# A change to a kernel

A Trainium2 kernel in raw Bass. Each change is traced through the code before it is run; then its result is given, and at the end why.

## The inputs

The reference program's inputs, by name, type and shape:

~~~text
x: float32 [32, 128, 128]
cond_1024: float32 [32, 128]
L0_cond_W: float32 [128, 256]
L0_cond_b: float32 [128]
L0_cond_alpha: float32 [128]
L0_attn_Wq: float32 [128, 128]
L0_attn_bq: float32 [128]
L0_attn_Wk: float32 [128, 128]
L0_attn_bk: float32 [128]
L0_attn_Wv: float32 [128, 128]
L0_attn_bv: float32 [128]
L0_attn_Wo: float32 [128, 128]
L0_attn_bo: float32 [128]
L0_attn_rel_k_emb: float32 [257, 8]
L0_attn_rel_v_emb: float32 [257, 8]
L0_cond2_Wx: float32 [128, 128]
L0_cond2_Wh: float32 [128, 128]
L0_cond2_b: float32 [128]
L0_ffn_router_w: float32 [8, 128]
L0_ffn_expert_w1: float32 [8, 512, 128]
L0_ffn_expert_b1: float32 [8, 512]
L0_ffn_expert_w2: float32 [8, 128, 512]
L0_ffn_expert_b2: float32 [8, 128]
~~~

## The kernel

This version passes the check below. Parts that the changes do not touch are left out, as marked.

~~~python
from contextlib import ExitStack
import concourse.bass as bass
from concourse import mybir
F32 = mybir.dt.float32
U32 = mybir.dt.uint32
I32 = mybir.dt.int32
ALU = mybir.AluOpType
ACT = mybir.ActivationFunctionType
AX = mybir.AxisListType
P = 128
B = 32
T = 128
D = 128
H = 16
DH = D // H
QUAD = 4
NHG = H // QUAD
BANK = 512
E = 8
FF = 512
FC = FF // P
TC = BANK // B
NCH = T // TC
JT = BANK // P
GB = 4
NG = B // GB
N = B * T
NT = N // P
CAP = N + P
NS = 71
NULL = NS - 2 * N // P
MT = NT + 1
REL = 2 * T - 1
LOWEST = -3.0e38
def build(nc, a):
    with ExitStack() as ctx:
        def sb(name, shape, dt=F32):
            return ctx.enter_context(nc.sbuf_tensor(name, shape, dt))
        def sem(name):
            return ctx.enter_context(nc.semaphore(name))
        s2_dram = nc.dram_tensor("s2_scratch", (H * B, T, T), F32).ap()
# ... lines 42 to 54 left out
        OT = q_all[:].rearrange("p b t -> p (b t)").rearrange("p (t b) -> p t b", b=B)
        xT = k_all[:].rearrange("p b t -> p (b t)").rearrange("p (t b) -> p t b", b=B)
        TOT = hs[:].rearrange("p t b -> p (t b)").rearrange("p (b h d) -> p b h d", h=H, d=DH)
        att = ctx.enter_context(ExitStack())
        def sba(name, shape, dt=F32):
            return att.enter_context(nc.sbuf_tensor(name, shape, dt))
        KB = [sba(f"KB{i}", [P, QUAD, QUAD, T]) for i in range(2)]
        HH = H // 2
        RING = 4
# ... lines 64 to 67 left out
        def sbs(name, shape, dt=F32):
            return scan.enter_context(nc.sbuf_tensor(name, shape, dt))
# ... lines 70 to 75 left out
        RK = sbs("RK", [P, REL])
        QD = [sbs(f"QD{i}", [P, QUAD, QUAD, B]) for i in range(3)]
        SETS = 4
        stage = [sbs(f"s2stage{i}", [P, NHG, QUAD, T]) for i in range(SETS)]
        banks = ctx.enter_context(nc.psum_tensor("banks", [P, 8 * BANK], F32))
        ps = [banks[:, i * BANK:(i + 1) * BANK] for i in range(8)]
# ... lines 82 to 109 left out
        VG = B // 4
        parts = ((0, 1), (1, 3), (3, 4))
        PARTS = len(parts)
        NQ = T // QUAD
        LATE = 9
        def state(t):
            return hs[:, t, :] if t >= 0 else h0[:]
        def relk_window(j, t):
            return RK[32 * j:32 * j + 32, T - 1 - t:2 * T - 1 - t]
        def load_keys(sp, g):
            for h in range(QUAD):
                sp.dma_start(KB[g % 2][h::QUAD, h], k_all[h::QUAD, 4 * g:4 * g + 4, :]).then_inc(s_kb[g % 2], 16)
        s2_in = s2_dram.rearrange("(h p r) q k -> q h p r k", h=H, r=2)
        def load_relative(sp, U):
            b, half = U // 2, U % 2
            src = s2_in[:, b % H:b % H + 1, half * HH:(half + 1) * HH, b // H:b // H + 1, :]
            sp.dma_start(s2t[U % RING][:], src.rearrange("q a p r k -> q (a p r) k")).then_inc(s_s2l[U % RING], 16)
        def values(pe, g, bank):
            for j in range(4):
                mm = pe.matmul(ps[bank][:, j * D:(j + 1) * D], hs[:, :, 4 * g + j], wv[:], start=True, stop=True)
            mm.then_inc(s_vps, 1)
        def copy_values(dve, g, bank):
            dve.wait_ge(s_vps, g + 1)
            dve.tensor_tensor(V9[:, 4 * g:4 * g + 4, :, 0:DH], ps[bank][:].rearrange("p (b h d) -> p b h d", b=4, d=DH),
                              bv_bc[:].rearrange("p (h d) -> p h d", d=DH).unsqueeze(1).broadcast_to([P, 4, H, DH]),
                              ALU.add).then_inc(s_vf, 1)
        def quad(G):
            return slice(QUAD * G, QUAD * G + QUAD)
        with nc.Block() as block:
# ... lines 139 to 171 left out
            def _(pe):
                pe.wait_ge(s_scan_in, 16 * 4)
                def column_products(bank, lo, hi, w, moving, first, last):
                    for c in range(QUAD):
                        at = slice(32 * c, 32 * c + 32)
                        mm = pe.matmul(ps[bank][at, lo:hi], w[:, at], moving, start=first, stop=last,
                                       tile_position=(0, 32 * c), skip_group_check=True)
                    return mm
                def project(w, bank, G):
                    return column_products(bank, 0, QUAD * B, w, hs[:, quad(G), :], True, True)
                def input_sums(G):
                    if G == 0 or G == QUAD:
                        pe.wait_ge(s_x[G // QUAD], 16)
                    column_products(G % 2, 0, QUAD * B, wz, xT1[:, quad(G), :], True, False)
                def query_sums(G):
                    if G == 0:
                        pe.wait_ge(s_att_in, 16 * 4)
                    else:
                        pe.wait_ge(s_qf, G)
                    project(wq, 2, G).then_inc(s_qps, 1)
                def key_sums(G):
                    if G:
                        pe.wait_ge(s_kf, G)
                    project(wk, 3, G).then_inc(s_kps, 1)
# ... lines 196 to 211 left out
                for t in range(T):
                    SG, k = t // QUAD, t % QUAD
                    G = SG - 2
# ... lines 215 to 250 left out
                def copy_keys(G):
                    act.wait_ge(s_kps, G + 1)
                    act.activation(k_all[:, :, quad(G)].rearrange("p b t -> p t b"),
                                   ps[3][:, 0:QUAD * B].rearrange("p (t b) -> p t b", b=B), ACT.Identity,
                                   bias=cols[:, 3:4]).then_inc(s_kf, 1)
# ... lines 256 to 267 left out
                def copy_last(G):
                    act.wait_ge(s_s2, G + 1)
                    act.wait_ge(s_s2w[G % SETS], 16 * (G // SETS))
                    for j in (2, 3):
                        op = act.activation(stage[G % SETS][:, j].rearrange("p q k -> p (q k)"), ps[4 + j][:], ACT.Copy)
                    op.then_inc(s_s2e, 1)
# ... lines 274 to 283 left out
            def _(dve):
                dve.wait_ge(s_scan_in, 16 * 4)
                dve.tensor_scalar(leak[:], cols[:, 1:2], -1.0, 1.0, ALU.mult, ALU.add).then_inc(s_leak, 1)
                def copy_queries(G):
                    sums = ps[2][:, 0:QUAD * B].rearrange("p (t b) -> p t b", b=B)
                    dve.wait_ge(s_qps, G + 1)
                    dve.tensor_scalar(q_all[:, :, quad(G)].rearrange("p b t -> p t b"), sums, cols[:, 2:3], None,
                                      ALU.add).then_inc(s_qf, 1)
                def copy_scores(G, x):
                    if x == 0:
                        dve.wait_ge(s_s2, G + 1)
                        if G >= SETS:
                            dve.wait_ge(s_s2w[G % SETS], 16 * (G // SETS))
                    lo, hi = parts[x]
                    dve.tensor_copy(stage[G % SETS][:, lo:hi].rearrange("p g q k -> p (g q k)"),
                                    banks[:, (4 + lo) * BANK:(4 + hi) * BANK]).then_inc(s_s2c, 1)
                for t in range(T):
                    SG, k = t // QUAD, t % QUAD
                    G = SG - 2
# ... lines 303 to 333 left out
                dve.tensor_copy(wf[:], ps[2][:, 0:D])
                dve.tensor_tensor(bias2[:], ps[2][:, D:D + 1], cols[:, 5:6], ALU.add).then_inc(s_wfc, 1)
            @block.gpsimd
            def _(pool):
# ... lines 338 to 341 left out
                def block_queries(G):
                    pool.wait_ge(s_qf, G + 1)
                    if G >= 3:
                        pool.wait_ge(s_s2, G - 2)
                    for h in range(QUAD if G < NQ - 1 else 2):
                        t = QUAD * (G + 1) + 1 + h // 2
                        if h % 2 == 0 and t < T:
                            pool.wait_ge(s_pre, t + 1)
                        op = pool.tensor_scalar(QD[G % 3][:, :, h, :], q_all[:, :, quad(G)].rearrange("p b t -> p t b"),
                                                mask[:, h:h + 1], None, ALU.mult)
                    op.then_inc(s_qd, 1)
# ... lines 353 to 355 left out
        def column_products(pe, bank, lo, hi, w, moving, first=True, last=True):
            for c in range(QUAD):
                at = slice(32 * c, 32 * c + 32)
                mm = pe.matmul(ps[bank][at, lo:hi], w[:, at], moving, start=first, stop=last,
                               tile_position=(0, 32 * c), skip_group_check=True)
            return mm
        def inputs_of_scan2(pe, m, w, columns, lo, n, first):
            return column_products(pe, m % 2, lo * B, (lo + n) * B, w,
                                   columns[:, m * TC + lo:m * TC + lo + n, :], first and lo == 0, False)
        with ExitStack() as st4:
            def sb4(name, shape, dt=F32):
                return st4.enter_context(nc.sbuf_tensor(name, shape, dt))
            UG = 2 * GB
            NU = NG * UG
            LEAD = 3
            PAIRS = B // 2
            QL = 32
            QJ = T // QL
            JOBS = 4
            JOB_AT = (1, 2, 3, 4)
            PIECE_AT = (5, 6, 8, 9)
            LAST_PIECE_AT = (5, 6, 7, 7)
            QPJ = QL // JOBS
            GBH = GB * H
            PT = [sb4(f"PT{i}", [P, GBH // 2, T // 2 + 1, 2, 2]) for i in range(2)]
# ... lines 381 to 411 left out
            def relative_jobs(S, odd):
                g, s = S // UG, S % UG
                return 0 if g < 1 else 2 * (min(g, NG) - 1) + (sum(x % 2 == odd and x < s for x in JOB_AT) if g < NG else 0)
            def bank6_jobs(S):
                return max(0, (S - 1) // 2) + relative_jobs(S, 1)
            def w1_copied(b):
                return bank6_jobs(2 * b + 2) + 1
            def pieces_before(S):
                return sum(UG * (g + 1) + x < S for g in range(NG - 1)
                           for x in (PIECE_AT if g < NG - 2 else LAST_PIECE_AT))
            with nc.Block() as block:
                @block.sync
                def _(sp):
                    for U in range(RING // 2, NU):
                        if U >= RING:
                            sp.wait_ge(s_add, U - RING + 1)
                        load_relative(sp, U)
                        if U % UG == UG // 2 and 0 < U // UG < NG - 1:
                            sp.wait_ge(s_s1, UG * (U // UG))
                            load_keys(sp, U // UG + 1)
                    for i in range(2):
                        sp.wait_ge(s_kb[i], NG // 2 * 16 * QUAD)
                    sp.dma_start(xT[:], a["xT"]).then_inc(s_xb, 16)
                    sp.wait_ge(s_xb, 16)
                @block.gpsimd
                def _(pool):
                    def shift(U):
                        pool.wait_ge(s_add, U + 1)
                        pool.tensor_tensor(sc[U % RING][:], sc[U % RING][:],
                                           mx[U % RING][:].unsqueeze(2).broadcast_to([P, HH, T]), ALU.subtract)\
                            .then_inc(s_sub, 1)
                    def add_value(b):
                        if b == 0:
                            pool.wait_ge(s_tot, 2)
                        pool.wait_ge(s_wn, b + 1)
                        pool.wait_ge(s_acc2, pieces_before(2 * b + 4))
                        pool.tensor_tensor(TOT[:, b], TOT[:, b], wn[b % 2][:], ALU.add).then_inc(s_acc1, 1)
                    def add_relative(n, values):
                        to = TOT[:, n % 2 * H:(n % 2 + 1) * H, n // 2, :]
                        turned = w2q[n % 2][:, :, 0:DH]
                        pool.wait_ge(s_w2t, n + 1)
                        pool.wait_ge(s_rec, n + 1)
                        pool.tensor_tensor(turned, turned, rec[:, n * H:(n + 1) * H].unsqueeze(2)
                                           .broadcast_to([P, H, DH]), ALU.mult).then_inc(s_w2n, 1)
                        pool.wait_ge(s_w2n, n + 1)
                        pool.wait_ge(s_acc1, values)
                        pool.tensor_tensor(to, to, w2q[n % 2][:, :, 0:DH], ALU.add).then_inc(s_acc2, 1)
                    def clear(i):
                        at = slice(i * B // 2, (i + 1) * B // 2)
                        pool.memset(TOT[:, at], 0.0).then_inc(s_tot, 1)
# ... lines 462 to 477 left out
                def _(pe):
                    def content_scores(b):
                        g = b // GB
                        if b % GB == 0:
                            pe.wait_ge(s_kb[g % 2], (g // 2 + 1) * (16 * QUAD))
                        if b:
                            pe.wait_ge(s_add, 2 * b)
                        for j in range(QUAD):
                            mm = pe.matmul(ps[j][:], q_all[32 * j:32 * j + 32, b, :],
                                           KB[g % 2][32 * j:32 * j + 32, :, b % GB, :], start=True, stop=True,
                                           tile_position=(32 * j, 0))
                            if j % 2:
                                mm.then_inc(s_s1, 1)
                    def turn_scores(U):
                        pe.wait_ge(s_sub, U + 1)
                        for x in range(2):
                            if U:
                                pe.wait_ge(s_exp, 2 * U - 1 + x)
                            blocked = ps[4 + x][:].rearrange("p (a q h x) -> p a h q x", a=2, h=2, x=2)
                            for j in range(4):
                                mm = pe.transpose(blocked[:, j // 2, j % 2], sc[U % RING][:, 4 * x + j, :], ident[:])
                            mm.then_inc(s_tr, 1)
                    def value_product(b):
                        S = 2 * b + 2
# ... lines 502 to 515 left out
                    def relative_product(g, k, bank):
                        for ql in range(k * QPJ, (k + 1) * QPJ):
                            for j in range(QJ):
                                q = QL * j + ql
                                mm = pe.matmul(ps[bank][32 * j:32 * j + DH, ql % QPJ * GBH:(ql % QPJ + 1) * GBH],
                                               relv[:, T - 1 - q, :], PT[g % 2][:, :, q // 2, :, q % 2],
                                               start=True, stop=True, tile_position=(0, 32 * j))
                        mm.then_inc(s_w2, 1)
                    def turn_values(b):
                        pe.wait_ge(s_e6, w1_copied(b))
                        if b == 0:
                            pe.wait_ge(s_vf, VG)
                        else:
                            pe.wait_ge(s_wn, b)
                            pe.wait_ge(s_e7, relative_jobs(2 * b + 3, 0))
                        for i in range(4):
                            mm = pe.transpose(ps[7][:, i * T:(i + 1) * T], w1e[:, i * T:(i + 1) * T], ident[:])
                        mm.then_inc(s_w1t, 1)
# ... lines 534 to 578 left out
                    def scores(U):
                        r = U % RING
                        dve.wait_ge(s_s1, U + 1)
                        dve.wait_ge(s_s2l[r], (U // RING + 1) * 16)
                        if U >= RING:
                            dve.wait_ge(s_tr, (U - RING + 1) * 2)
                        for h in range(HH):
                            op = dve.tensor_tensor_reduce(out=sc[r][:, h, :],
                                                          in0=ps[2 * (U % 2) + h // 4][:, h % 4 * T:(h % 4 + 1) * T],
                                                          in1=s2t[r][:, h, :], scale=1.0, scalar=LOWEST, op0=ALU.add,
                                                          op1=ALU.max, accum_out=mx[r][:, h:h + 1])
                        op.then_inc(s_add, 1)
                    def normalise_values(b):
                        turned = ps[7][:].rearrange("p (h r) -> p h r", r=32)
                        at = rec[:, b * H:(b + 1) * H].unsqueeze(2)
                        dve.wait_ge(s_w1t, b + 1)
                        dve.reciprocal(at, turned[:, :, DH:DH + 1]).then_inc(s_rec, 1)
                        dve.wait_ge(s_rec, b + 1)
                        if b >= 2:
                            dve.wait_ge(s_acc1, b - 1)
                        dve.tensor_tensor(wn[b % 2][:], turned[:, :, 0:DH], at.broadcast_to([P, H, DH]), ALU.mult)\
                            .then_inc(s_wn, 1)
                    def turn_relative(n):
                        if n >= 2:
                            dve.wait_ge(s_acc2, n - 1)
                        dve.transpose(w2q[n % 2][:].rearrange("p h r -> p (h r)"),
                                      w2e[:, n % GB * H:(n % GB + 1) * H, :].rearrange("p h q -> p (h q)"))\
                            .then_inc(s_w2t, 1)
# ... lines 607 to 632 left out
                    def numerators(U):
                        g, u = U // UG, U % UG
                        pairs = PT[g % 2][:, :, 0:T // 2].rearrange("p a q h x -> p a (q h x)")
                        if u == 0 and g >= 2:
                            act.wait_ge(s_w2, JOBS * (g - 1))
                        for x in range(2):
                            act.wait_ge(s_tr, 2 * U + x + 1)
                            act.activation(pairs[:, 2 * (2 * u + x):2 * (2 * u + x) + 2],
                                           ps[4 + x][:].rearrange("p (a r) -> p a r", a=2), ACT.Exp,
                                           scale=DH ** -0.5).then_inc(s_exp, 1)
                    def copy_relative(g, k, bank, done):
                        act.wait_ge(s_w2, JOBS * g + k + 1)
                        if k == 0 and g >= 1:
                            act.wait_ge(s_w2t, GB * g)
                        act.activation(w2e[:, :, k * QPJ:(k + 1) * QPJ],
                                       ps[bank][:].rearrange("p (q n) -> p n q", n=GBH), ACT.Copy).then_inc(done, 1)
# ... lines 649 to 667 left out
        SEG = NCH * E
        x1r = sb("x1r", [P, NT, D])
        xg_dram = nc.dram_tensor("expert_inputs", (E * CAP + NULL * P, D + 1), F32).ap()
        yg_dram = nc.dram_tensor("expert_outputs", (2 * N + (E + NULL) * P, D), F32).ap()
        h2 = [sb(f"h2_{i}", [P, TC, B]) for i in range(2)]
        w1a = sb("w1a", [P, E, FF + FC])
        w2all = sb("w2all", [P, E, FC * D + D])
        widths = {"rwT": E, "upper": P, "iota": E, "ebase": E, "marks": E * MT, "hops": 2 * SEG, "turns": 2,
                  "padid": E + NULL, "destf": 2 * JT, "bo": D}
# ... lines 677 to 689 left out
        cut = sb("cut", [P, E])
# ... lines 691 to 698 left out
        rows = [sb(f"rows{i}", [P, 2 * JT, D + 1]) for i in range(2)]
        slotu = [sb(f"slotu{i}", [P, 2 * JT], U32) for i in range(2)]
        top = sb("top", [P, JT, 8])
        topi = sb("topi", [P, JT, 8], U32)
        topf = sb("topf", [P, JT, 8])
        lg = sb("lg", [P, JT, E])
# ... lines 705 to 731 left out
        s_slot = sem("rows_and_slots_ready")
        s_sc = [sem(f"rows_scattered{i}") for i in range(2)]
        s_slotf = sem("slot_numbers_ready")
        s_init = sem("routing_start_values_set")
        s_tab = sem("tile_table_ready")
        s_end = sem("expert_ends_ready")
        s_val = sem("tile_values_ready")
        s_row = sem("tile_values_in_rows")
        s_fill = sem("padding_scattered")
        WEIGHTS_IN = 2 * 16 * E
        VLINKS = 20
        RX = 8
        CA = 5
        NA = 4 * RX
        NB = NS - NA
        ALINKS = 7
        TLINKS = 16
        SPREAD = 2 * RX
        assert NA <= (2 * CA * BANK - E * (P - 1)) // P and NB >= 2 * N // P + E - 1 - NA
        def tiles_until(c):
            return 2 * (max(c, CA - 1) + 1) * BANK // P + E - 1
        def before(m, j):
            return h2[m % 2][:, j - 1, :] if j else h2[1 - m % 2][:, TC - 1, :] if m else hc[:]
        def chunks(step):
            for m in range(NCH + 1):
                step(m, m < NCH, m >= 1)
        xr = [sb(f"xr{i}", [P, D + 1]) for i in range(RX)]
        yr = [sb(f"yr{i}", [P, D]) for i in range(RX)]
        xt = [sb(f"xt{i}", [P, P]) for i in range(2)]
        w1b = [sb(f"w1b{i}", [P, FF + FC]) for i in range(2)]
        w2b = [sb(f"w2b{i}", [P, FC * D + D]) for i in range(2)]
        hid = [sb(f"hid{i}", [P, FC, P]) for i in range(2)]
        s_xr = [sem(f"tile_rows_loaded{i}") for i in range(RX)]
        s_ys = [sem(f"tile_outputs_scattered{i}") for i in range(RX)]
        s_tx = sem("tile_transposed")
        s_xt = sem("tile_columns_ready")
        s_w1 = sem("first_weights_ready")
        s_up = sem("hidden_sums_ready")
        s_hid = sem("hidden_ready")
        s_dn = sem("output_sums_ready")
        s_yr = sem("tile_outputs_ready")
        s_w2r = sem("second_weights_ready")
        s_tpass = sem("gpsimd_tile_wait_passed")
        UNROLLED = SPREAD + 2 * RX
        def over_tiles(eng, step, late=None):
            for i in range(UNROLLED // RX):
                if late and i == UNROLLED // RX - 1:
                    late()
                for k in range(RX):
                    step(i, k, i * RX + k, True, True)
            with eng.Fori(UNROLLED // RX, NS // RX) as i:
                for k in range(RX):
                    step(i, k, i * RX + k, True, True)
            for k in range(RX - 1):
                i = NS // RX
                step(i, k, i * RX + k, k < RX - 2, k < RX - 3)
        RY = 4
        yb = [sb(f"yb{i}", [P, 2, JT, D]) for i in range(RY)]
        s_yb = [sem(f"expert_outputs_loaded{i}") for i in range(RY)]
        s_o0 = sem("first_choice_added")
        s_sum = sem("chunk_summed")
        s_out = sem("output_written")
        COMBINE = 50
        def loaded_behind(c):
            return max(tiles_until(c) - 1 + RX, COMBINE + 2 + 2 * c)
        def stored_behind(c):
            return COMBINE + JT * (c + 1) + RX - 2
        assert all(COMBINE + JT * c >= loaded_behind(c) - RX + 4 for c in range(NCH - 1))
        def fill(eng, e):
            end = eng.value_load(ends[0:1, e:e + 1], min_val=0, max_val=E * CAP - P)
            eng.dma_start(xg_dram[bass.ds(end, P), :], pad[:, e, :]).then_inc(s_fill, 16)
        pause = sb("pause", [P, P])
        s_pause = sem("gpsimd_paused")
        def scatter_step(c, k):
            return (c + 1) * TC + 11 + 2 * k
        behind_scan = [(NCH - 2, k) for k in range(2 * JT) if scatter_step(NCH - 2, k) >= T]
        left_over = behind_scan + [(NCH - 1, k) for k in range(2 * JT)]
        scatter_tiles = dict(zip((1, 2, 4, 5, 7, 9, 11, 13, 15, 17, 19, 21, 23), left_over, strict=True))
        assert scatter_tiles[9] == (NCH - 1, 0) and scatter_step(NCH - 3, 2 * JT - 1) < T
        with nc.Block() as block:
            @block.sync
            def _(sp):
                sp.dma_start(packed[:], a["packed"]).then_inc(s_rin, 16)
                sp.dma_start(x1r[:], a["xrow"]).then_inc(s_xrow, 16)
                sp.wait_ge(s_pad, 1)
                sp.dma_start(xg_dram[E * CAP:, :].rearrange("(n p) w -> p n w", p=P), pad[:, E:, :]).then_inc(s_null, 16)
                sp.wait_ge(s_null, 16)
                for e in range(E):
                    sp.wait_ge(s_h2, (e // 2 + 1) * TC + 1)
                    sp.dma_start(w1a[:, e], a["w1b1"][:, e]).then_inc(s_win, 16)
                    sp.dma_start(w2all[:, e], a["w2b2"][:, e]).then_inc(s_win, 16)
                sp.wait_ge(s_win, WEIGHTS_IN)
                sp.wait_ge(s_tab, ALINKS)
                for o in range(2):
                    sp.wait_ge(s_sc[o], (CA + 1 - o) // 2 * 16 * 2 * JT)
                def load(t):
                    i, k = t // RX, t % RX
                    first = sp.value_load(tab[0:1, 1, t:t + 1], min_val=0, max_val=E * CAP + (NULL - 1) * P)
                    if i:
                        sp.wait_ge(s_ys[k], i * 16)
                    sp.dma_start(xr[k][:], xg_dram[bass.ds(first, P), :]).then_inc(s_xr[k], 16)
                yin = yg_dram[0:2 * N, :].rearrange("(x c p j) d -> c x p j d", x=2, j=JT, p=P)
                rows_out = a["out"].rearrange("(c p j) d -> c p j d", j=JT, p=P)
                def load_outputs(c):
                    if c >= RY:
                        sp.wait_ge(s_sum, c - RY + 1)
                    for x in range(2):
                        sp.dma_start(yb[c % RY][:, x], yin[c, x]).then_inc(s_yb[c % RY], 16)
                def store(c, sums, lo=0, hi=JT):
                    sp.wait_ge(s_sum, sums)
                    sp.dma_start(rows_out[c][:, lo:hi], x1r[:, c * JT + lo:c * JT + hi, :]).then_inc(s_out, 16)
                for t in range(NS):
                    if t == NA:
                        sp.wait_ge(s_fill, 16 * E)
                        for o in range(2):
                            sp.wait_ge(s_sc[o], NCH // 2 * 16 * 2 * JT)
                        sp.wait_ge(s_tab, TLINKS)
                    load(t)
                    if t == SPREAD:
                        sp.wait_ge(s_end, 1)
                    if SPREAD <= t < SPREAD + E:
                        fill(sp, t - SPREAD)
                    for c in range(NCH - 1):
                        if t == loaded_behind(c):
                            load_outputs(c)
                        if t == stored_behind(c):
                            store(c, c + 1)
                for c in range(NCH - 1):
                    if stored_behind(c) >= NS and COMBINE + JT * (c + 1) < NS:
                        store(c, c + 1)
                for k in range(RX):
                    sp.wait_ge(s_ys[k], 16 * (NS // RX + (k < NS % RX)))
                load_outputs(NCH - 1)
                for c in range(NCH - 1):
                    if COMBINE + JT * (c + 1) >= NS:
                        store(c, c + 1)
                store(NCH - 1, NCH, 0, JT // 2)
                store(NCH - 1, NCH + 1, JT // 2, JT)
                sp.wait_ge(s_out, 16 * (NCH + 1))
            @block.tensor
            def _(pe):
                def step(m, scan_on, route_on):
                    r, o = m % 2, 1 - m % 2
                    if not scan_on:
                        pe.wait_ge(s_h2, T + 1)
                    if m == 1:
                        pe.wait_ge(s_init, 1)
                    for j in range(TC):
                        if scan_on:
                            t = m * TC + j
                            pe.wait_ge(s_h2, t + 1)
                            column_products(pe, r, j * B, (j + 1) * B, wh2, before(m, j), False, True).then_inc(s_r, 1)
                            if 6 <= j < 10 and m + 1 < NCH:
                                inputs_of_scan2(pe, m + 1, wx2, xT, 4 * (j - 6), 4, True)
                            if 11 <= j < 15 and m + 1 < NCH:
                                inputs_of_scan2(pe, m + 1, wf, OT, 4 * (j - 11), 4, False)
                            if j in (0, 1, 10, 15):
                                k = (0, 1, 10, 15).index(j)
                                if k == 0 and m >= 2:
                                    pe.wait_ge(s_x1r, m - 1)
                                outputs = OT[:, m * TC + 4 * k:m * TC + 4 * k + 4, :].rearrange("p t b -> p (t b)")
                                mm = column_products(pe, 6 - m % 2, k * P, (k + 1) * P, outputs, wo[:])
                                if k == JT - 1:
                                    mm.then_inc(s_y, 1)
                        if scan_on and j in (5, 9, 13):
                            if j == 5 and m == 0:
                                pe.wait_ge(s_rin, 16)
                            if j == 5 and 1 <= m < NCH - 1:
                                pe.wait_ge(s_ea, m)
                            if j == 5 and m == NCH - 1:
                                pe.wait_ge(s_tab, ALINKS)
                            logits(m, (j - 5) // JT)
                        if not route_on:
                            continue
                        c = m - 1
                        at_rt = 3 if scan_on else 6
                        def rows_of(k):
                            mm = column_products(pe, at_rt, k * P, (k + 1) * P, states(o, k), ident[:])
                            if k == JT - 1:
                                mm.then_inc(s_rt, 1)
                        if j == 1:
                            logits(c, JT - 1)
                        if j == 2:
                            pe.wait_ge(s_slot, c + 1)
                        if 2 <= j < 2 + JT:
                            if scan_on:
                                rows_of(j - 2)
                            elif j == 2:
                                for k in range(JT):
                                    rows_of(k)
                        if j == 7 and scan_on:
                            positions(c, 4, 0)
                        if j == 15 and scan_on and c == CA:
                            table_rows(0)
                def states(r, k):
                    return h2[r][:].rearrange("p t b -> p (t b)")[:, k * P:(k + 1) * P]
                def logits(c, k):
                    mm = column_products(pe, 2 if c < NCH - 1 else 7, k * E, (k + 1) * E, states(c % 2, k), rwT[:])
                    if k == JT - 1:
                        mm.then_inc(s_lg, 1)
                def positions(c, bank, lo):
                    pe.wait_ge(s_sel, c + 1)
                    chosen = both[:].rearrange("p j e -> p (j e)")
                    column_products(pe, bank, lo, lo + JT * E, upper, chosen)
                    column_products(pe, bank, lo + JT * E, lo + 2 * JT * E, ones, chosen).then_inc(s_pos, 1)
                def table_rows(n):
                    pe.wait_ge(s_val, n + 1)
                    pe.matmul(ps[7][0:32, P:3 * P], ones[:, 0:32], spread[:].rearrange("p v s -> p (v s)"), start=True,
                              stop=True, tile_position=(0, 0), skip_group_check=True).then_inc(s_row, 1)
# ... lines 941 to 943 left out
                def turn(i, k, s):
                    pe.wait_ge(s_xr[k % RX], i * 16 + 16)
                    pe.wait_ge(s_xt, s + 1)
                    pe.transpose(ps[k % 2][:, 0:P], xr[k % RX][:, 0:D], ident[:]).then_inc(s_tx, 1)
                def up(k, s):
                    pe.wait_ge(s_xt, s + 3)
                    pe.wait_ge(s_w1, s + 1)
                    pe.wait_ge(s_hid, s + 1)
                    for f in range(FC):
                        mm = pe.matmul(ps[2 + k % 2][:, f * P:(f + 1) * P], w1b[k % 2][:, f * P:(f + 1) * P], xt[k % 2][:],
                                       start=True, stop=True)
                    mm.then_inc(s_up, 1)
# ... lines 956 to 958 left out
                def step(i, k, s, has_next, has_second):
                    if has_second:
                        turn(i + (k + 2) // RX, k + 2, s + 2)
                    if has_next:
                        up(k + 1, s + 1)
                    if isinstance(s, int) and s == 4:
                        positions(NCH - 1, 7, JT * E)
                    if isinstance(s, int) and s == 12:
                        table_rows(1)
                    pe.wait_ge(s_hid, s + 3)
                    pe.wait_ge(s_w2r, s + 1)
                    pe.wait_ge(s_yr, s + 1)
                    for f in range(FC):
                        mm = pe.matmul(ps[4 + k % 2][:, 0:D], hid[k % 2][:, f, :], w2b[k % 2][:, f * D:(f + 1) * D],
                                       start=(f == 0), stop=(f == FC - 1))
                    mm.then_inc(s_dn, 1)
                over_tiles(pe, step)
            @block.scalar
            def _(act):
                act.sem_inc(s_h2, 1)
                def step(m, scan_on, route_on):
                    r = m % 2
                    for j in range(TC):
                        if scan_on:
                            t = m * TC + j
                            act.wait_ge(s_r, t + 1)
                            act.activation(h2[r][:, j, :], ps[r][:, j * B:(j + 1) * B], ACT.Tanh,
                                           bias=bias2[:]).then_inc(s_h2, 1)
                        if route_on and scan_on and j == 5:
                            act.wait_ge(s_ea, m)
                            act.activation(ex[:], lg[:], ACT.Exp).then_inc(s_eb, 1)
# ... lines 990 to 994 left out
                def gelu(k, s):
                    act.wait_ge(s_up, s + 3)
                    act.wait_ge(s_dn, s + 1)
                    for f in range(FC):
                        op = act.activation(hid[k % 2][:, f, :], ps[2 + k % 2][:, f * P:(f + 1) * P], ACT.Gelu,
                                            bias=w1b[k % 2][:, FF + f:FF + f + 1])
                    op.then_inc(s_hid, 1)
                def weights(k, s):
                    e = act.value_load(tab[0:1, 0, bass.ds(s, 1)], min_val=0, max_val=E - 1)
                    act.wait_ge(s_hid, s + 1)
                    act.wait_ge(s_up, s + 1)
                    act.activation(w1b[k % 2][:].unsqueeze(1), w1a[:, bass.ds(e, 1), :], ACT.Copy).then_inc(s_w1, 1)
                weights(0, 0)
                weights(1, 1)
                gelu(0, 0)
                def step(i, k, s, has_next, has_second):
                    if has_second:
                        weights(k, s + 2)
                    if has_next:
                        gelu(k + 1, s + 1)
                def late():
                    act.wait_ge(s_tab, TLINKS)
# ... lines 1017 to 1021 left out
            def _(pool):
                pool.wait_ge(s_rin, 16)
                pool.memset(ones[:], 1.0)
                pool.memset(pad[:, :, 0:D], 0.0)
                pool.tensor_copy(pad[:, :, D].bitcast(U32), padid[:]).then_inc(s_pad, 1)
                def step(m, scan_on, route_on):
                    if not route_on:
                        return
                    if not scan_on:
                        return
                    c = m - 1
                    pool.wait_ge(s_slot, c + 2)
                    for k in range(2 * JT):
                        if scatter_step(c, k) < T:
                            pool.wait_ge(s_h2, scatter_step(c, k) + 1)
                            scatter(c, k)
                def scatter(c, k):
                    o = c % 2
                    pool.indirect_dma_start(xg_dram, bass.IndirectOffsetOnAxis(slotu[o][:, k:k + 1], 0),
                                            rows[o][:, k, :], None).then_inc(s_sc[o], 16)
                chunks(step)
                rests = [0]
                def rest():
                    rests[0] += 1
                    pool.memset(pause[:], 0.0).then_inc(s_pause, 1)
                    pool.wait_ge(s_pause, rests[0])
                def step(i, k, s, has_next, has_second):
                    pool.wait_ge(s_yr, s + 3)
                    pool.sem_inc(s_tpass, 1)
                    pool.indirect_dma_start(yg_dram, bass.IndirectOffsetOnAxis(xr[k][:, D:].bitcast(U32), 0),
                                            yr[k][:], None).then_inc(s_ys[k], 16)
                    if isinstance(s, int) and s in scatter_tiles:
                        c, n = scatter_tiles[s]
                        if (c, n) == (NCH - 1, 0):
                            pool.wait_ge(s_slot, NCH + 1)
                        rest()
                        scatter(c, n)
                        rest()
                over_tiles(pool, step)
            @block.vector
            def _(dve):
                dve.sem_inc(s_slot, 1)
                dve.wait_ge(s_rin, 16)
                dve.wait_ge(s_pad, 1)
                for i, at in enumerate((E, SEG)):
                    dve.memset(jumps[i][:, :, at:], 0.0)
                dve.tensor_copy(offs[:, 0, :], ebase[:]).then_inc(s_init, 1)
                dve.wait_ge(s_init, 1)
                def add_rows(m):
                    at = x1r[:, m * JT:(m + 1) * JT, :]
                    dve.tensor_tensor(at, at, bo_bc[:].unsqueeze(1).broadcast_to([P, JT, D]), ALU.add).then_inc(s_bo, 1)
                    dve.wait_ge(s_y, m + 1)
                    dve.wait_ge(s_bo, m + 1)
                    dve.tensor_tensor(at, ps[6 - m % 2][:].rearrange("p (j d) -> p j d", d=D), at, ALU.add).then_inc(s_x1r, 1)
                n = [0]
                def tlink(op):
                    n[0] += 1
                    op.then_inc(s_tab, 1)
                    dve.wait_ge(s_tab, n[0])
                def count(out, lo, op, link):
                    link(dve.tensor_tensor(gt[:, :, lo:], offs[:, 0, :].unsqueeze(2).broadcast_to([P, E, MT - lo]),
                                           marks[:, :, lo:], op))
                    link(dve.tensor_reduce(out, gt[:, :, lo:], AX.X, ALU.add))
                def tile_values(i):
                    tlink(dve.tensor_reduce(value[:], jumps[i][:], AX.X, ALU.add))
                    dve.tensor_tensor(spread[:], ident[:].unsqueeze(1).broadcast_to([P, 2, P]),
                                      value[:].unsqueeze(2).broadcast_to([P, 2, P]), ALU.mult).then_inc(s_val, 1)
                def tile_table(i, lo, hi):
                    dve.wait_ge(s_row, i + 1)
                    tlink(dve.tensor_copy(tab[0:32, :, lo:hi],
                                          ps[7][0:32, P:3 * P].rearrange("p (v s) -> p v s", v=2)[:, :, 0:hi - lo]))
                def early_table(part):
# ... lines 1094 to 1097 left out
                    if part == 1:
                        dve.tensor_scalar(leaps[:], full[:], float(-P), float(CAP), ALU.mult, ALU.add)
                        tlink(dve.tensor_tensor_scan(filled[:], ones[:, 0:E], full[:], 0.0, ALU.mult, ALU.add))
                        dve.tensor_scalar(cut[:], filled[:], float(NA), None, ALU.min)
                        dve.scalar_tensor_tensor(out=jumps[0][:, 0, 0:E], in0=filled[:], scalar=turns[:, 0:1],
                                                 in1=ones[:, 0:E], op0=ALU.is_le, op1=ALU.mult)
# ... lines 1104 to 1106 left out
                        tlink(dve.tensor_tensor(begun[:, 0, 1:E], cut[:, 1:E], cut[:, 0:E - 1], ALU.subtract))
                        dve.tensor_scalar(jumps[1][:, 1, SEG + 1:], begun[:, 0, 0:1], float(P), None, ALU.mult)
                        tile_values(0)
                    if part == 2:
                        tile_table(0, 0, NA)
                        assert n[0] == ALINKS, n
                def late_table(part):
# ... lines 1114 to 1117 left out
                    if part == 1:
# ... lines 1119 to 1121 left out
                        dve.tensor_tensor(shift[:, 0:SEG - 1], each[:, 1:SEG], each[:, E:SEG + E - 1], ALU.subtract)
                        dve.tensor_scalar(shift[:, SEG - 1:], each[:, SEG + E - 1:], -1.0, None, ALU.mult)
                    if part == 2:
                        tlink(dve.tensor_tensor_scan(passed[:], ones[:, 0:SEG], fresh[:], 0.0, ALU.mult, ALU.add))
                        tlink(dve.scalar_tensor_tensor(out=shift[:], in0=shift[:], scalar=float(P), in1=hops[:, 1, :],
                                                       op0=ALU.mult, op1=ALU.add))
                        dve.scalar_tensor_tensor(out=jumps[1][:, 0, 0:SEG], in0=passed[:], scalar=turns[:, 0:1],
                                                 in1=hops[:, 0, :], op0=ALU.is_le, op1=ALU.mult)
# ... lines 1130 to 1137 left out
                def link(c, op):
                    k[0] += 1
                    op.then_inc(s_v, 1)
                    dve.wait_ge(s_v, c * VLINKS + k[0])
                def over_e(v):
                    return v.unsqueeze(len(v.shape)).broadcast_to([*v.shape, E])
                def choose(c, bank, part):
# ... lines 1145 to 1157 left out
                    if part == 2:
# ... lines 1159 to 1161 left out
                        link(c, op)
                        dve.tensor_tensor(both[:], sel[:, 0], sel[:, 1], ALU.add).then_inc(s_sel, 1)
                def state_rows(c, bank, part):
                    to = rows[c % 2]
                    if part == 0:
                        dve.wait_ge(s_rt, c + 1)
                        if c >= 2:
                            dve.wait_ge(s_sc[c % 2], c // 2 * 16 * 2 * JT)
                    dve.tensor_copy(to[:, part * JT:(part + 1) * JT, 0:D], ps[bank][:].rearrange("p (j d) -> p j d", d=D))
                    if part == 1:
                        link(c, dve.tensor_copy(to[:, :, D].bitcast(U32), destf[:]))
                        link(c, dve.tensor_scalar(destf[:], destf[:], float(BANK), None, ALU.add))
                def slots(c, bank, lo, part):
                    if part == 0:
                        dve.wait_ge(s_pos, c + 1)
                        totals = ps[bank][:, lo + JT * E:lo + 2 * JT * E].rearrange("p (j e) -> p j e", e=E)
                        for j in range(JT):
                            link(c, dve.tensor_tensor(offs[:, j + 1, :], offs[:, j, :], totals[:, j, :], ALU.add))
                    if part == 1:
                        link(c, dve.tensor_tensor(pos[:], ps[bank][:, lo:lo + JT * E].rearrange("p (j e) -> p j e", e=E),
                                                  offs[:, 0:JT, :], ALU.add))
                        dve.tensor_copy(offs[:, 0, :], offs[:, JT, :])
                        link(c, dve.tensor_tensor(exs[:], sel[:], pos[:].unsqueeze(1).broadcast_to([P, 2, JT, E]), ALU.mult))
                    if part == 2:
                        dve.tensor_reduce(slotf[:], exs[:], AX.X, ALU.add).then_inc(s_slotf, 1)
                        dve.wait_ge(s_slotf, c + 1)
                        dve.tensor_copy(slotu[c % 2][:], slotf[:].rearrange("p x j -> p (x j)")).then_inc(s_slot, 1)
                def weights(c):
                    dve.wait_ge(s_eb, c + 1)
                    dve.tensor_reduce(small[:, 0, :], ex[:], AX.X, ALU.add)
                    link(c, dve.tensor_tensor(exs[:], sel[:], ex[:].unsqueeze(1).broadcast_to([P, 2, JT, E]), ALU.mult))
                    link(c, dve.tensor_reduce(er[:], exs[:], AX.X, ALU.add))
                    link(c, dve.tensor_tensor(small[:, 1, :], er[:, 0], er[:, 1], ALU.add))
                    link(c, dve.scalar_tensor_tensor(out=small[:, 2, :], in0=small[:, 0, :], scalar=1e-9,
                                                     in1=small[:, 1, :], op0=ALU.mult, op1=ALU.add))
                    link(c, dve.reciprocal(small[:, 3, :], small[:, 2, :]))
                    op = dve.tensor_tensor(wts[:, :, c * JT:(c + 1) * JT], er[:],
                                           small[:, 3, :].unsqueeze(1).broadcast_to([P, 2, JT]), ALU.mult)
                    if c == NCH - 1:
                        link(c, op)
                def step(m, scan_on, route_on):
                    if not route_on:
                        return
                    if not scan_on:
                        return
                    c = m - 1
                    k[0] = 0
                    for part in range(3):
                        choose(c, 2, part)
                    for part in range(2):
                        state_rows(c, 3, part)
                    for part in range(3):
                        slots(c, 4, 0, part)
                    if c == CA:
                        early_table(1)
                    weights(c)
                    count(begun[:, c + 1, :], 0, ALU.is_gt, lambda op: link(c, op))
                    assert k[0] == VLINKS, k
                    if c == CA - 1:
                        early_table(0)
                    if c == CA:
                        early_table(2)
                    if m == 1:
                        dve.wait_ge(s_xrow, 16)
                        add_rows(0)
                    add_rows(m)
                    dve.wait_ge(s_slot, c + 2)
# ... lines 1229 to 1244 left out
                dve.sem_inc(s_xt, 2)
                dve.sem_inc(s_yr, 2)
                def columns(k, s):
                    dve.wait_ge(s_tx, s + 1)
                    dve.wait_ge(s_up, s + 1)
                    dve.tensor_copy(xt[k % 2][:], ps[k % 2][:, 0:P]).then_inc(s_xt, 1)
                def tile_weights(k, s):
                    e = dve.value_load(tab[0:1, 0, s:s + 1], min_val=0, max_val=E - 1)
                    dve.wait_ge(s_dn, s + 1)
                    dve.wait_ge(s_yr, s + 1)
                    dve.tensor_scalar(w2b[k % 2][:].unsqueeze(1), w2all[:, bass.ds(e, 1), :], 1.0, None, ALU.mult)\
                        .then_inc(s_w2r, 1)
                columns(0, 0)
                columns(1, 1)
                tile_weights(0, 0)
                def add_choices(c, part, last):
                    held = yb[c % RY]
                    for x in range(2):
                        for j in part:
                            n = c * JT + j
                            op = dve.scalar_tensor_tensor(out=x1r[:, n, :], in0=held[:, x, j, :],
                                                          scalar=wts[:, x, n:n + 1], in1=x1r[:, n, :],
                                                          op0=ALU.mult, op1=ALU.add)
                        if x == 0:
                            firsts[0] += 1
                            op.then_inc(s_o0, 1)
                            dve.wait_ge(s_o0, firsts[0])
                    if last:
                        op.then_inc(s_sum, 1)
                firsts = [0]
                def combine(s):
                    c, j = (s - COMBINE) // JT, (s - COMBINE) % JT
                    if j == 0:
                        dve.wait_ge(s_yb[c % RY], c // RY * 32 + 32)
                    add_choices(c, (j,), j == JT - 1)
                for s in range(NS):
                    turn, slot = s // RX, s % RX
                    if s + 2 < NS:
                        columns(s + 2, s + 2)
                    if s + 1 < NS:
                        tile_weights(s + 1, s + 1)
                    if s < SPREAD:
                        route_last(s)
                    if s >= COMBINE:
                        combine(s)
                    dve.wait_ge(s_dn, s + 3)
                    if turn:
                        dve.wait_ge(s_ys[slot], turn * 16)
                    dve.wait_ge(s_w2r, s + 1)
                    dve.tensor_tensor(yr[slot][:], ps[4 + s % 2][:, 0:D], w2b[s % 2][:, FC * D:], ALU.add).then_inc(s_yr, 1)
                for s in range(NS, COMBINE + JT * (NCH - 1)):
                    combine(s)
                weights(NCH - 1)
                c = NCH - 1
                dve.wait_ge(s_yb[c % RY], c // RY * 32 + 32)
                add_choices(c, (0, 1), True)
                add_choices(c, (2, 3), True)
def kernel(x, cond_1024, L0_cond_W, L0_cond_b, L0_cond_alpha, L0_attn_Wq, L0_attn_bq, L0_attn_Wk, L0_attn_bk,
           L0_attn_Wv, L0_attn_bv, L0_attn_Wo, L0_attn_bo, L0_attn_rel_k_emb, L0_attn_rel_v_emb,
           L0_cond2_Wx, L0_cond2_Wh, L0_cond2_b, L0_ffn_router_w, L0_ffn_expert_w1, L0_ffn_expert_b1,
           L0_ffn_expert_w2, L0_ffn_expert_b2):
    import numpy as np
    import concourse.bacc as bacc
    from concourse.bass_utils import run_bass_kernel_spmd
    f = np.asarray
    dh = np.arange(P).reshape(QUAD, QUAD, DH).transpose(0, 2, 1).ravel()
    xt = f(x).transpose(2, 1, 0)
    def rows(v):
        return np.tile(np.asarray(v, np.float32)[None, :], (P, 1))
    last_e, not_end = np.arange(NCH * E) % E == E - 1, np.arange(NCH * E) < NCH * E - 1
    arrays = {
        "xT": xt,
        "xrow": f(x).transpose(1, 0, 2).reshape(NT, P, D).transpose(1, 0, 2),
        "wod": f(L0_attn_Wo),
        "xz": np.stack([np.zeros_like(xt), xt], axis=-1),
        "condT": f(cond_1024).T,
        "wh": f(L0_cond_W)[:, :D].T, "wz": f(L0_cond_W)[:, D:].T,
# ... lines 1322 to 1327 left out
        "mask": np.tile(np.eye(QUAD, dtype=np.float32), (P // QUAD, 1)),
        "relv": f(L0_attn_rel_v_emb)[REL:0:-1],
        "ident": np.eye(P, dtype=np.float32),
        "w1b1": np.concatenate([f(L0_ffn_expert_w1).transpose(2, 0, 1),
                                f(L0_ffn_expert_b1).reshape(E, FC, P).transpose(2, 0, 1)], axis=2),
        "w2b2": np.concatenate([f(L0_ffn_expert_w2).reshape(E, D, FC, P).transpose(3, 0, 2, 1).reshape(P, E, FC * D),
                                rows(f(L0_ffn_expert_b2).ravel()).reshape(P, E, D)], axis=2),
        "packed": np.concatenate([
            f(L0_ffn_router_w).T, np.triu(np.ones((P, P), np.float32), 1), rows(np.arange(E)), rows(np.arange(E) * CAP),
            rows((np.arange(E)[:, None] * CAP + np.arange(MT)[None, :] * P).ravel()),
            rows(np.concatenate([np.where(last_e, 1 - E, 1) * not_end, np.where(last_e & (not_end > 0), 1 - E, 1) * CAP])),
            np.arange(P)[:, None] * np.array([[1, P]]),
            2 * N + np.arange(E + NULL)[None, :] * P + np.arange(P)[:, None],
            (np.arange(2)[None, :, None] * N + np.arange(JT)[None, None, :]
             + np.arange(P)[:, None, None] * JT).reshape(P, 2 * JT),
            rows(f(L0_attn_bo))], axis=1).astype(np.float32),
    }
    arrays = {n: np.ascontiguousarray(v) for n, v in arrays.items()}
    nc = bacc.Bacc("TRN2", target_bir_lowering=False, num_devices=1)
    a = {n: nc.dram_tensor(f"in_{n}", v.shape, mybir.dt.from_np(v.dtype), kind="ExternalInput").ap()
         for n, v in arrays.items()}
    a["out"] = nc.dram_tensor("out_rows", (T * B, D), F32, kind="ExternalOutput").ap()
# ... lines 1350 to 1354 left out
~~~

## The check

Each version is built for the chip and then run in the instruction-level simulator with its race detector on. The run must end, and the outputs must be finite and agree with the reference within bounds. A version can fail by a data race, a semaphore race, a deadlock, NaN or inf, wrong values, a read of memory that it has not written, or a refusal by the build. The simulator fills memory that was never written with NaN and refuses most reads of bytes that still belong to an earlier tile.

## Change 1, to the kernel above

~~~diff
--- before.py
+++ after.py
@@ -756,7 +756,7 @@
             for m in range(NCH + 1):
                 step(m, m < NCH, m >= 1)
         xr = [sb(f"xr{i}", [P, D + 1]) for i in range(RX)]
-        yr = [sb(f"yr{i}", [P, D]) for i in range(RX)]
+        yr = [sb(f"yr{i}", [P, D + 1]) for i in range(RX)]
         xt = [sb(f"xt{i}", [P, P]) for i in range(2)]
         w1b = [sb(f"w1b{i}", [P, FF + FC]) for i in range(2)]
         w2b = [sb(f"w2b{i}", [P, FC * D + D]) for i in range(2)]
@@ -828,10 +828,13 @@
                     i, k = t // RX, t % RX
                     first = sp.value_load(tab[0:1, 1, t:t + 1], min_val=0, max_val=E * CAP + (NULL - 1) * P)
                     if i:
-                        sp.wait_ge(s_ys[k], i * 16)
+                        sp.wait_ge(s_yr, t - RX + 3)
                     sp.dma_start(xr[k][:], xg_dram[bass.ds(first, P), :]).then_inc(s_xr[k], 16)
                 yin = yg_dram[0:2 * N, :].rearrange("(x c p j) d -> c x p j d", x=2, j=JT, p=P)
                 rows_out = a["out"].rearrange("(c p j) d -> c p j d", j=JT, p=P)
+                def scattered(tiles):
+                    for k in range(RX):
+                        sp.wait_ge(s_ys[k], 16 * ((tiles - 1 - k) // RX + 1))
                 def load_outputs(c):
                     if c >= RY:
                         sp.wait_ge(s_sum, c - RY + 1)
@@ -853,6 +856,7 @@
                         fill(sp, t - SPREAD)
                     for c in range(NCH - 1):
                         if t == loaded_behind(c):
+                            scattered(t - RX + 1)
                             load_outputs(c)
                         if t == stored_behind(c):
                             store(c, c + 1)
@@ -1048,8 +1052,8 @@
                 def step(i, k, s, has_next, has_second):
                     pool.wait_ge(s_yr, s + 3)
                     pool.sem_inc(s_tpass, 1)
-                    pool.indirect_dma_start(yg_dram, bass.IndirectOffsetOnAxis(xr[k][:, D:].bitcast(U32), 0),
-                                            yr[k][:], None).then_inc(s_ys[k], 16)
+                    pool.indirect_dma_start(yg_dram, bass.IndirectOffsetOnAxis(yr[k][:, D:].bitcast(U32), 0),
+                                            yr[k][:, 0:D], None).then_inc(s_ys[k], 16)
                     if isinstance(s, int) and s in scatter_tiles:
                         c, n = scatter_tiles[s]
                         if (c, n) == (NCH - 1, 0):
@@ -1290,8 +1294,9 @@
                     dve.wait_ge(s_dn, s + 3)
                     if turn:
                         dve.wait_ge(s_ys[slot], turn * 16)
+                    dve.tensor_copy(yr[slot][:, D:].bitcast(U32), xr[slot][:, D:].bitcast(U32))
                     dve.wait_ge(s_w2r, s + 1)
-                    dve.tensor_tensor(yr[slot][:], ps[4 + s % 2][:, 0:D], w2b[s % 2][:, FC * D:], ALU.add).then_inc(s_yr, 1)
+                    dve.tensor_tensor(yr[slot][:, 0:D], ps[4 + s % 2][:, 0:D], w2b[s % 2][:, FC * D:], ALU.add).then_inc(s_yr, 1)
                 for s in range(NS, COMBINE + JT * (NCH - 1)):
                     combine(s)
                 weights(NCH - 1)
~~~

### Trace

1. Hunks in order.
- `yr` grows from `[P, D]` to `[P, D + 1]`, in 8 slots.
- SP `load(t)` replaces its wait on `s_ys[k]` with `s_yr >= t - RX + 3`. It writes `xr[k]`.
- New helper `scattered(tiles)`: SP waits on all eight `s_ys[k]`.
- `scattered(t - RX + 1)` is called before `load_outputs(c)` in the tile loop.
- The Pool scatter takes its indices from `yr[k][:, D:]` and its data from `yr[k][:, 0:D]`, instead of `xr[k][:, D:]` and `yr[k][:]`.
- DVE gains a `tensor_copy` of column D from `xr[slot]` to `yr[slot]` as U32. The add now writes `yr[slot][:, 0:D]`.

2. Space and shapes. Each slot grows from 512 to 516 bytes per partition. The growth is small, and the whole total cannot be formed because allocations are left out. The add writes `[P, 128]` from `ps[4 + s % 2][:, 0:D]` and `w2b[s % 2][:, FC * D:]`, both 128 wide, so the narrower slice is needed and is there. The scatter source is 128 floats with a row step of 129, and `yg_dram` rows are D wide, so widths agree. `rows[o][:, k, :]` is likewise a slice with a larger partition step.

3. Is the copy legal and exact? Both operands are SBUF, `[P, 1]`, U32 on a 4-byte address. The Trainium skill's VectorE page says compute is fp32 internally, with integers exact below 2^24. The largest index is below 2N + (E + NULL)·P = 8192 + 15·128 = 10112, so every index survives. It has one tensor input, so the two-quadrant condition for two SBUF inputs does not arise from it.

4. Does the copy read `xr` after its load has landed? DVE reaches it past `dve.wait_ge(s_dn, s + 3)`. `weights` on ACT and `tile_weights` on DVE wait on `s_dn` at s + 1, so the count runs two ahead; the lines that start it are left out. Under that offset, s_dn = 3 means tile 0's down matmuls finished. PE issued them after `turn` for that tile, which waits `s_xr[k % RX] >= i * 16 + 16`. For a middle tile, s = 20: slot 4, i = 2, s_xr[4] >= 48, before s_dn = 23. For s = 70: slot 6, i = 8, s_xr[6] >= 144. The load is ordered before the copy through PE. The first two turns lie in left-out lines, but tile 0 and 1 columns need their transposes: `columns` waits `s_tx >= s + 1` before the up matmuls can use `xt`.

5. Can load t overwrite `xr` too early, now that the scatter wait is gone? Readers of slot k for tile t − 8 are PE's transpose of `0:D`, and DVE's copy of column D; Pool's index read has moved to `yr`. SP waits for `s_yr >= t - 5`. `dve.sem_inc(s_yr, 2)` puts the count at 2, and tile s raises it to s + 3.
- t = 8: wait 3, met by tile 0's add.
- t = 40: wait 35, met by tile 32's add.
- t = 70: wait 65, met by tile 62's add.

The transpose precedes s_dn for that tile, so it is done. The copy carries no increment of its own: does the add's increment cover it? The copy comes earlier in the same DVE stream; the Trainium skill's PSUM page calls the VectorE queue strict FIFO, and the VectorE page says the next op does not start until the pipe empties. The add's completion therefore follows the copy's reads and its write. The warning about a stale same-engine read concerns a DVE op consuming what the previous one just wrote; the add reads neither `yr` nor `xr`, so it does not apply.

6. Can the copy overwrite an index column that an earlier scatter still reads? The line sits after `if turn: dve.wait_ge(s_ys[slot], turn * 16)`. At s = 8 it needs 16 on slot 0, that is scatter 0 complete; at s = 70 it needs 128 on slot 6, that is tiles 6, 14, ... 62, eight scatters. At s < 8 there is no previous reader. Both the new column and the old columns are covered by that wait.

7. Does Pool see the index column written? Pool waits `s_yr >= s + 3`, the add's increment, which follows the copy. This holds inside the `Fori` body as well, where s = i·RX + k and slot k is the static loop index, matching DVE's s % RX. In the tail, i = 8 and k = 0..6 gives tiles 64..70.

8. Semaphore counts. s_yr has increments from DVE only, in order, so SP's new wait cannot be met by a different engine's increment. s_xr[k]: load t follows DVE's add of tile t − 8, which follows PE's wait for that slot's earlier load, so two loads never share the count in flight. s_ys[k]: scatter s needs the add of s, which DVE issues only after the full count of scatter s − 8. A value of 16n therefore means n full scatters, and the intermediate-count hazard of overlapping DMAs on one semaphore is absent.

9. Removed waits: what did load's `s_ys` wait also protect? It ordered `load_outputs` behind the scatters into `yg_dram`. The new helper must cover tiles 0..t − 8. For t = 54, tiles = 47: k = 0 gives 46 // 8 + 1 = 6 (tiles 0, 8, ..., 40); k = 6 gives 40 // 8 + 1 = 6 (up to 46); k = 7 gives 39 // 8 + 1 = 5 (up to 39). Sum 7·6 + 5 = 47, exact. `loaded_behind` values: c = 0 and 1 at 54, then 56, 58, 60, 62, and 70 for c = 6. `tiles_until` is 47 for c up to 4, 55 for 5, 63 for 6; the covered counts are 47, 47, 49, 51, 53, 55, 63. All suffice. Chunk 7 is loaded after the retained full `s_ys` wait: k = 0..6 asks 144, k = 7 asks 128, totalling 71.

10. Does the helper create a cycle? At t it wants scatter t − 8. Pool needs only DVE's add of that tile, whose load was issued long before. `combine` first needs chunk c at step 50 + 4c: c = 0 at 50 wants tile 46 scattered; c = 6 at 74 wants tile 62. Both adds precede those steps on DVE. The `load_outputs` wait on `s_sum` keeps its place after the load; c = 4 at t = 60 wants chunk 0 summed, which DVE does at step 53, needing no load beyond tile 55, already issued.

11. Other effects of earlier loads: the `t == NA` waits and `s_end` before `fill` are unmoved, so table reads and late expert rows stay guarded. `s_tpass` keeps its increment, and no printed line waits on it.

12. Weighing. No printed line yields an unordered pair, a short count or a cycle. The riskiest access is load t overwriting `xr[k]` column D under `s_yr`, closed by the copy standing before the add whose `.then_inc(s_yr, 1)` SP awaits; the second is reuse of `yr` column D, closed by `dve.wait_ge(s_ys[slot], turn * 16)`. The forecast is a pass, with residual doubt over unseen allocation and left-out lines.

Verdict before the run: it passes the check (chance of passing: 91 in 100).

### Result

The version passed the check. It also gave the right result on a Trainium2 chip.

## Why change 1 passed

A near version failed with a data race:

~~~text
RaceCondition: Single-core race (core 0)
READ(expert_outputs) without proper synchronization with prior op WRITE(expert_outputs) that updates tile_outputs_scattered1 to 112, but this READ only waited on tile_outputs_scattered1 >= 96. Both are SDMA packets (numbered per (queue, engine) ring, over the whole run, in the order their producers registered them): prior is packet #113 on SWDGE queue 0 (qPoolDynamic) engine 0; current is packets on HWDGE queue of SP (qSPDynamicHW) engines 0,1,2,3,4,5,6,7,8,9,10,11,12,13,14,15 (#249 on engine 0): different DMA queues, and nothing but a waited semaphore orders packets across queues. Remedy: wai [cut]
[cut]
~~~

From that version to this one:

~~~diff
--- before.py
+++ after.py
@@ -833,4 +833,7 @@
                 yin = yg_dram[0:2 * N, :].rearrange("(x c p j) d -> c x p j d", x=2, j=JT, p=P)
                 rows_out = a["out"].rearrange("(c p j) d -> c p j d", j=JT, p=P)
+                def scattered(tiles):
+                    for k in range(RX):
+                        sp.wait_ge(s_ys[k], 16 * ((tiles - 1 - k) // RX + 1))
                 def load_outputs(c):
                     if c >= RY:
@@ -854,4 +857,5 @@
                     for c in range(NCH - 1):
                         if t == loaded_behind(c):
+                            scattered(t - RX + 1)
                             load_outputs(c)
                         if t == stored_behind(c):
~~~

The place most easily broken is `load_outputs`. The passing kernel's `sp.wait_ge(s_ys[k], i * 16)` in `load` guarded the reuse of `xr[k]` and also ordered `yin` reads behind the scatters into `yg_dram`; load 57 made SP wait for 112 on `s_ys[1]`. The new `sp.wait_ge(s_yr, t - RX + 3)` shows only that DVE finished the add of tile t − 8. Through `dve.wait_ge(s_ys[slot], turn * 16)` it reaches scatters one turn further back.

In the near version SP's 96 on `tile_outputs_scattered1` fits that path: DVE waited 6 · 16 before tile 49's add, while tile 49's own scatter brings 112. The message names no chunk. Likely it is chunk 5, read at t = 62, since `tiles_until(5)` is 55. There `scattered(55)` asks slot 1 for 16 · ((55 − 1 − 1) // 8 + 1) = 112.

The rule is in the message and in the Trainium skill's DMA page: as the message puts it, nothing but a waited semaphore orders packets across queues, and as the page puts it, once the full increment has arrived, the data has landed. Reuse of `xr` is closed by the copy of column D preceding the add that increments `s_yr`; reuse of `yr` is closed by DVE's `s_ys` wait.

The trace in hindsight. Step 9 decided it: it found the second duty of the removed wait and counted `scattered` correctly, 47 tiles at t = 54 and 55 at t = 62. The result settles in the check the doubts of steps 4 and 12 about left-out lines.

False in step 4: "`weights` on ACT and `tile_weights` on DVE wait on `s_dn` at s + 1". ACT's `weights` waits on `s_hid` and `s_up`; it is `gelu` that waits on `s_dn`.

False in step 5: "the next op does not start until the pipe empties". The VectorE page adds that a next op that is not held starts earlier, so the order of copy and add there rests on the strict FIFO queue alone.

To carry over. When a slot-reuse wait is replaced by one on an earlier event, list every other access the old wait ordered, here the `yg_dram` reads behind the scatters, and check that each gets a wait for the full DMA count.
